# A change to a kernel

A Trainium2 kernel in raw Bass. Each change is traced through the code before it is run; then its result is given, and at the end why.

## The inputs

The reference program's inputs, by name, type and shape:

~~~text
x: float32 [16, 256, 256]
ctx_1024: float32 [16, 256, 256]
L0_xattn_gamma_media: float32 [256]
L0_xattn_beta_media: float32 [256]
L0_xattn_gamma_lat: float32 [256]
L0_xattn_beta_lat: float32 [256]
L0_xattn_Wq: float32 [256, 1024]
L0_xattn_bq: float32 [1024]
L0_xattn_Wkv: float32 [256, 2048]
L0_xattn_bkv: float32 [2048]
L0_xattn_Wo: float32 [1024, 256]
L0_xattn_bo: float32 [256]
L0_ffn_W1: float32 [1024, 256]
L0_ffn_b1: float32 [1024]
L0_ffn_W2: float32 [256, 1024]
L0_ffn_b2: float32 [256]
L0_ffn_scale: float32 []
L1_xattn_Wq_w: float32 [256, 256]
L1_xattn_Wq_b: float32 [256]
L1_xattn_Wk_w: float32 [256, 256]
L1_xattn_Wk_b: float32 [256]
L1_xattn_Wv_w: float32 [256, 256]
L1_xattn_Wv_b: float32 [256]
L1_ffn_Wg: float32 [8, 256, 256]
L1_ffn_Wu: float32 [8, 256, 256]
L1_ffn_Wd: float32 [8, 256, 256]
L1_ffn_Wr: float32 [256, 8]
L1_ffn_temperature: float32 [1]
~~~

## The kernel

This version passes the check below. Parts that the changes do not touch are left out, as marked.

~~~python
import concourse.bass as bass
from concourse import mybir
from contextlib import ExitStack
from dataclasses import dataclass
from typing import Any, Callable
F32 = mybir.dt.float32
F32R = mybir.dt.float32r
ACT = mybir.ActivationFunctionType
ALU = mybir.AluOpType
AX = mybir.AxisListType
P = 128
B = 16
S = 256
D = 256
ST = S // P
DC = D // P
EPS = 1e-5
def f32(ap):
    return ap.bitcast(F32)
# ... lines 20 to 24 left out
    def put(self, name, shape, dt=F32, raw=False, odd=None):
        size = 4
        for n in shape[1:]:
            size *= n
        if odd is not None:
            self.top = (self.top - 64 * odd + 127) // 128 * 128 + 64 * odd
        assert self.top + size <= self.end, (name, self.top + size - self.end)
        t = self.nc.alloc_sbuf_tensor_at(name, shape, dt, offset=self.top)
        r = self.nc.alloc_sbuf_tensor_at(name + "_raw", shape, F32, offset=self.top) if raw else None
        self.top += (size + 31) // 32 * 32
        return (r, t) if raw else t
# ... lines 36 to 63 left out
    def __init__(self, names, first, before=None, step=0, turn=None):
        self.names, self.first, self.before = names, first, before
# ... lines 66 to 68 left out
    def bank(self, i, banks):
        return (self.first + i) % banks
# ... lines 71 to 77 left out
def latent_attention(nc, ctx, mem, x, ctx_in, x1, g_media, b_media, g_lat, b_lat, Wq, bq, Wkv, bkv, Wo, bo):
    H = 8
    DH = Wq.shape[1] // H
    INNER = H * DH
    KT = 2 * ST
    SK = KT * P
    QSCALE = float(DH) ** -0.5
    RING = 4
    HALF = INNER // 2
# ... lines 87 to 122 left out
    last = Order(turn_fills(True, False) + [("O", H - 1)], tail_first, Order(loop_names, 0))
    def sem(name):
        return ctx.enter_context(nc.semaphore("a_" + name))
    of = mem.of
    low = of["small"]
    wvh, (raw_v, wvl) = of["w_values"].put("a_wvh", [P, DC, INNER], F32R, odd=0), of["w_values"].put(
        "a_wvl", [P, DC, INNER], F32R, raw=True, odd=0)
# ... lines 130 to 142 left out
    pr = of["scores"].put("a_pr", [P, 2, ST, SK])
# ... lines 144 to 149 left out
    bq_raw, bq_s = low.put("a_bq_raw", [P, H]), low.put("a_bq_s", [P, H])
# ... lines 151 to 154 left out
    veps, rstd = low.put("a_veps", [P, 3, ST]), low.put("a_rstd", [P, 3, ST])
    nmax, rsum, rinv = (low.put(n, [P, 2, ST]) for n in ("a_nmax", "a_rsum", "a_rinv"))
    ident, mhalf = of["low"].put("ident", [P, P]), of["low"].put("mhalf", [P, ST])
    def pb(name):
        return ctx.enter_context(nc.psum_tensor(name, [P, 512], F32))
    ring = [pb(f"ring{i}") for i in range(RING)]
    sim = [pb(f"sim{i}") for i in range(ST)]
    ps_c, ps_x = pb("ps_c"), pb("ps_x")
# ... lines 163 to 165 left out
    consts = sem("consts")
    w_hi, w_lo, bq_ready = sem("w_hi"), sem("w_lo"), sem("bq_ready")
    ring_full, ring_hi, ring_lo = sem("ring_full"), sem("ring_hi"), sem("ring_lo")
# ... lines 169 to 171 left out
    ln_ready, lnT_ready, aff_ready, kv_ready = sem("ln_ready"), sem("lnT_ready"), sem("aff_ready"), sem("kv_ready")
    kv_hi = sem("kv_hi")
    sim_full, max_ready, exp_done, inv_ready, prob_ready = (
        sem(n) for n in ("sim_full", "max_ready", "exp_done", "inv_ready", "prob_ready"))
# ... lines 176 to 186 left out
        tiles = {"V": (raw_v, wvh, wvl), "K": (raw_k, wkh, wkl), "Q": (raw_q, wqh, wql), "O": (raw_o, woh, wol)}[part[0]]
# ... lines 188 to 506 left out
        def product(out, parts, left_h, left_l, right_h, right_l):
            for n, part in enumerate(parts):
                lh, ll, rh, rl = left_h(part), left_l(part), right_h(part), right_l(part)
                nc.tensor.matmul(out, lh, rh, start=(n == 0), stop=False)
                nc.tensor.matmul(out, lh, rl, start=False, stop=False)
                last = nc.tensor.matmul(out, ll, rh, start=False, stop=(n == len(parts) - 1))
            return last
# ... lines 514 to 613 left out
    def fill_count(h, name):
        at = sum(len(last_slot(k)) for k in range(h))
        return last.at(at + last.names[at:].index(name)) + 1
    names = ("consts", "kv_ready", "x1_ready", "x1_out", "ring_full", "ring_lo", "sim_full", "exp_done", "wo_full", "took")
# ... lines 618 to 624 stand in the diff
    E = Wg.shape[0]
    NL = 4
    A4 = D // NL
    GOLDEN_CENTER = 1.0 / 2.718281828459045
# ... lines 629 to 635 stand in the diff
    of = {name: region if name == "low" else region.over() for name, region in mem.of.items()}
    def put(region, name, shape, dt=F32, raw=False, odd=None):
        return of[region].put("b_" + name, shape, dt, raw, odd)
# ... lines 639 to 644 left out
    zm_part, zm = put("low", "zm_part", [P, S], F32R), put("low", "zm", [P, S], F32R, odd=0)
    gr = put("low", "gr", [P, ST, P], F32R)
    ROWS = 32
# ... lines 648 to 662 stand in the diff
    gel = [put("inputs", "gel", [P, ST * S])[:]]
    pr = put("inputs", "pr", [P, ST, S])
    gel.append(pr[:].rearrange("p t s -> p (t s)"))
# ... lines 666 to 675 stand in the diff
    ct_raw = put("values0", "ct_raw", [P, DC, S])
    gt = put("values0", "gt", [P, ST, P], F32R, odd=1)
# ... lines 678 to 682 left out
    HOME = ["w_keys"] * 2 + ["scores"] * 2 + ["values1"] * 4
    weh, we_raw, wel = [], [], []
    for e in range(E):
        weh.append(put(HOME[e], f"weh{e}", [P, 3, DC, D], F32R, odd=1))
        raw, low = put(HOME[e], f"wel{e}", [P, 3, DC, D], F32R, raw=True, odd=1)
        we_raw.append(raw)
        wel.append(low)
    a_ring, a_sim, ps_c, ps_x = first.banks
    ring = [a_sim[0], a_sim[1], ps_c, a_ring[0]]
# ... lines 692 to 698 stand in the diff
    w1_in, w2_in, wqkv_in = sem("w1_in"), sem("w2_in"), sem("wqkv_in")
    expert_in = [sem(f"expert_in{e}") for e in range(E)]
# ... lines 701 to 706 stand in the diff
    full = of_each("full", [n for n in BANK if n not in ("Y0", "Y1")])
    hi = of_each("hi", [n for n in BANK if n not in ("G", "O")])
    lo = of_each("lo", list(BANK))
    x1_in, x1_biased, x2_ready, x2_biased = (sem(n) for n in ("x1_in", "x1_biased", "x2_ready", "x2_biased"))
    y_full = sem("y_full")
    ct_in, ct_hi, ct_lo = sem("ct_in"), sem("ct_hi"), sem("ct_lo")
    stats_ready, var_ready, rstd_ready, ln_ready, veps_ready = (
# ... lines 714 to 716 left out
    gel_ready, max_ready = sem("gel_ready"), sem("max_ready")
    gate_full, up_full, silu_done, he_ready, he_hi, he_lo, down_full, acc_ready = (
        sem(n) for n in ("gate_full", "up_full", "silu_done", "he_ready", "he_hi", "he_lo", "down_full", "acc_ready"))
    sig_ready, dist_ready, exps_ready, wts_ready = (
        sem(n) for n in ("sig_ready", "dist_ready", "exps_ready", "wts_ready"))
# ... lines 722 to 730 left out
    def halves(bank):
        return bank[:].rearrange("p (c d) -> p c d", c=2)
# ... lines 733 to 736 left out
    def behind(tile, half):
        at = half * W2ROW + D
# ... lines 739 to 741 left out
    def fixed_piece(n):
        if n < 2:
            return [w[:, n, :] for w in (w1_raw, w1h, w1l)]
        c = slice((n - 2) * HC // 2, (n - 1) * HC // 2)
# ... lines 746 to 752 stand in the diff
    out_t = out.rearrange("b (t p) d -> b p t d", p=P)
    ct_t = ctxT.rearrange("b (c p) s -> b p c s", p=P)
    def sync(sp):
# ... lines 756 to 758 left out
        def updates_of(n):
# ... lines 760 to 766 left out
            for i in range(NL):
                for part in range(2):
                    row = 2 * (NL + i) + 1
                    for z in range(2):
                        at = 32 * part + 16 * z + i
                        sp.dma_start(f32(up2[at:at + 16 - i:NL, i * A4:(i + 1) * A4]), f32(ev2[row:row + 1, part]))\
                            .then_inc(up_in, 16)
        def experts_in(e):
# ... lines 775 to 782 stand in the diff
            sp.dma_start(tinv[:], temp.to_broadcast([P, 1])).then_inc(small_in, 16)
            sp.dma_start(wr_raw[:], Wr.rearrange("(c p) e -> p c e", p=P)).then_inc(small_in, 16)
            sp.dma_start(w1_raw[:], W1T.rearrange("(c p) n -> p c n", p=P)).then_inc(w1_in, 16)
            sp.dma_start(w2_rows(w2_raw), W2T.rearrange("(c p) d -> p c d", p=P)).then_inc(w2_in, 16)
        def beside(h, done):
            if done == "begin":
                sp.wait_ge(first.sems["kv_ready"], 2 * B)
                sp.wait_ge(first.sems["x1_out"], 32)
                sp.dma_start(x1_s[:], x1_t[0]).then_inc(x1_in, 16)
                updates_of(0)
            if done == "input":
# ... lines 794 to 801 stand in the diff
                experts_in(0)
                experts_in(1)
                updates_of(1)
                sp.wait_ge(first.sems["sim_full"], B * E * ST)
                experts_in(2)
                sp.wait_ge(first.sems["ring_full"], first.fill_count(7, ("T", 7, 1)))
                experts_in(3)
                sp.dma_start(ct_raw[:], ct_t[1]).then_inc(ct_in, 16)
                sp.wait_ge(first.sems["ring_full"], first.fill_count(8, ("O", 7)))
# ... lines 811 to 828 left out
    def gpsimd(pool):
# ... lines 830 to 837 left out
        def bias_x1(n):
            pool.wait_ge(ln_ready["A"], n + 1)
            nc.gpsimd.tensor_tensor(x1_s[:], x1_s[:], b2_b[:].unsqueeze(1).to_broadcast([P, ST, D]), ALU.add)\
                .then_inc(x1_biased, 1)
        def bias_x2(n):
# ... lines 843 to 848 stand in the diff
                nc.gpsimd.tensor_copy(
                    od[:, :, 0:8 * NL].rearrange("p c (i z h) -> p c i z h", i=NL, h=2)[:, :, :, :, part],
                    f32(xt[:, :, 2:2 + 2 * NL:2]).unsqueeze(3).to_broadcast([P, DC, NL, NL]))
            for xt, w2 in ((xth, w2h), (xtl, w2l)):
                for half in range(2):
                    last = nc.gpsimd.tensor_copy(
# ... lines 855 to 860 stand in the diff
                    last = nc.gpsimd.memset(f32(zero), 0.0)
                last.then_inc(consts, 1)
# ... lines 863 to 870 left out
        def beside(h, done):
            if (h, done) == (0, "begin"):
                rstd_of(0, "A")
            if (h, done) == (0, "probs"):
                pool.wait_ge(w12_lo, 4)
                odd_rows(0)
# ... lines 877 to 883 stand in the diff
                bias_x1(1)
            if (h, done) == (7, "probs"):
                odd_rows(1)
# ... lines 887 to 898 stand in the diff
            sections_of(pool, turn)
        return Beside(early, beside, rest)
    def scalar(act):
        def fixed_high(n):
# ... lines 903 to 912 stand in the diff
            nc.scalar.activation(high, raw, ACT.Copy).then_inc(warm_hi, 1)
        def context_high(t):
            act.wait_ge(ct_in, t * 16 + 16)
            raw = gel[0].rearrange("p (c s) -> p c s", c=DC) if isinstance(t, int) and t == 0 else ct_raw[:]
            nc.scalar.activation(cth[:], raw, ACT.Copy).then_inc(ct_hi, 1)
# ... lines 918 to 924 left out
        def gelu_high(t, n):
            act.wait_ge(full["H", n], t + 1)
            if n >= 2:
                act.wait_ge(lo["H", n - 2], t + 1)
            cd = halves(bank(t, ("H", n)))
            for k in range(2):
                last = nc.scalar.activation(gel[n % 2][:, k * S:(k + 1) * S], cd[:, k, :], ACT.Gelu,
                                            bias=b1_s[:, 2 * n + k:2 * n + k + 1])
            last.then_inc(gel_ready, 1)
            act.wait_ge(gel_ready, t * (HC // 2) + n + 1)
            nc.scalar.activation(hh[:, 2 * n:2 * n + 2, 0:S], gel[n % 2].rearrange("p (c s) -> p c s", c=2),
                                 ACT.Copy).then_inc(hi["H", n], 1)
# ... lines 937 to 948 stand in the diff
            nc.scalar.activation(ev2[:, 0], ln[0:ROWS, 0, :].rearrange("p (a m) -> p m a", m=NL), ACT.Copy)\
                .then_inc(ev_hi, 1)
        def z_high(n):
            act.wait_ge(full["Z"], n + 1)
            nc.scalar.activation(zm_part[:], bank(n, "Z")[:, 0:S], ACT.Copy, scale=lmask[:, 0:1]).then_inc(hi["Z"], 1)
        def g_high(t, k):
            act.wait_ge(y_full, t * (ST + 1) + k + 1)
            src = bank(t, f"Y{k}")[:, D:W2ROW].unsqueeze(1).to_broadcast([P, 2, 16])
            nc.scalar.activation(gr[:, k, 0:64].rearrange("p (e z) -> p e z", e=2)[:, :, 0:16], src, ACT.Copy,
                                 scale=lscale[:, 0:1]).then_inc(hi[f"Y{k}"], 1)
        def gt_copy(t):
            act.wait_ge(full["G"], t + 1)
            nc.scalar.activation(gt[:].rearrange("p t q -> p (t q)"), bank(t, "G")[:, 0:S], ACT.Copy)\
                .then_inc(lo["G"], 1)
        def softmax_exps(t):
# ... lines 964 to 970 stand in the diff
            act.wait_ge(up_full, t * E)
            copy_high(t, "C", xch[:])
        def tanh_high(t):
            act.wait_ge(lo["R"], t + 1)
            nc.scalar.activation(sig[:], dist[:], ACT.Tanh, scale=thalf[:, 0:1]).then_inc(hi["R"], 1)
        def routing_exps(t):
            act.wait_ge(dist_ready, t + 1)
            nc.scalar.activation(wz[:], dist[:], ACT.Exp, scale=-1.0 / 0.1).then_inc(exps_ready, 1)
            nc.scalar.activation(fb[:], dist[:], ACT.Exp, scale=-1.0 / 0.3).then_inc(exps_ready, 1)
        def early(h):
            if h >= 4:
# ... lines 982 to 992 stand in the diff
                z_high(0)
            if (h, done) == (1, ("K", 3)):
                gelu_high(0, 0)
            if (h, done) == (1, ("O", 0)):
# ... lines 997 to 1023 stand in the diff
            if (h, done) == (6, ("O", 5)):
                copy_high(0, "T", hh[:, PT, 0:S])
# ... lines 1026 to 1037 left out
                tanh_high(0)
# ... lines 1039 to 1058 stand in the diff
                    for k in range(ST):
                        g_high(t, k)
                    gt_copy(t)
# ... lines 1062 to 1068 stand in the diff
                        expert_high(e, j)
                silu(i, 4)
# ... lines 1071 to 1099 stand in the diff
                    c_high(t)
                if more:
# ... lines 1102 to 1108 left out
    def vector(dve):
# ... lines 1110 to 1120 left out
        def norm_apply(n, w, src):
# ... lines 1122 to 1125 left out
            last.then_inc(ln_ready[w], 1)
        def fixed_low(n):
# ... lines 1128 to 1140 stand in the diff
            nc.vector.tensor_tensor(dl, raw, f32(dh), ALU.subtract).then_inc(warm_lo, 1)
        def context_low(t):
            dve.wait_ge(ct_hi, t + 1)
            raw = gel[0].rearrange("p (c s) -> p c s", c=DC) if isinstance(t, int) and t == 0 else ct_raw[:]
            nc.vector.tensor_tensor(ctl[:], raw, f32(cth[:]), ALU.subtract).then_inc(ct_lo, 1)
# ... lines 1146 to 1166 left out
        def gelu_low(t, n):
            dve.wait_ge(hi["H", n], t + 1)
            nc.vector.tensor_tensor(hl[:, 2 * n:2 * n + 2, 0:S], gel[n % 2].rearrange("p (c s) -> p c s", c=2),
                                    f32(hh[:, 2 * n:2 * n + 2, 0:S]), ALU.subtract).then_inc(lo["H", n], 1)
# ... lines 1171 to 1183 stand in the diff
            nc.vector.tensor_tensor(ev2[:, 1], ln[0:ROWS, 0, :].rearrange("p (a m) -> p m a", m=NL), f32(ev2[:, 0]),
                                    ALU.subtract).then_inc(ev_lo, 1)
        def z_low(n):
            dve.wait_ge(hi["Z"], n + 1)
# ... lines 1188 to 1204 left out
            dve.wait_ge(x2_ready, t + 1)
# ... lines 1206 to 1212 stand in the diff
        def third_residual(t):
            dve.wait_ge(full["O"], t + 1)
            dve.wait_ge(x2_biased, t + 1)
            dve.wait_ge(lo["S"], t + 1)
            cd = halves(bank(t, "O"))
# ... lines 1218 to 1279 left out
        def early(h):
            if h >= 4:
                fixed_low(h - 4)
            if h == 7:
                dve.wait_ge(small_in, 16 * 8)
                dve.wait_ge(first.sems["consts"], 1)
                nc.vector.reciprocal(tinv[:], tinv[:]).then_inc(w_ready, 1)
                nc.vector.tensor_reduce(lmask[:], ident[:, 0:8 * NL].rearrange("p (n z h) -> p n z h", z=2, h=2)[:, :, 1, :],
                                        AX.XY, ALU.add).then_inc(w_ready, 1)
                dve.wait_ge(w_ready, 2)
# ... lines 1290 to 1295 stand in the diff
                dve.sem_inc(acc_ready, 2)
# ... lines 1297 to 1307 left out
            if (h, done) == (1, ("O", 0)):
# ... lines 1309 to 1340 stand in the diff
                maxima(0)
# ... lines 1342 to 1364 left out
        def rest():
            def turn(t, chain, more, warm):
# ... lines 1367 to 1370 left out
                for n in range(HC // 2):
                    if chain:
                        gelu_low(t, n)
# ... lines 1374 to 1389 stand in the diff
                weigh(i, 1)
                hidden(i, 3)
                if chain:
                    second_residual(t)
# ... lines 1394 to 1405 stand in the diff
                    norm_stats(t + 1, "A", x1_s)
                if chain:
# ... lines 1408 to 1421 stand in the diff
                hidden_low(i, 5)
                if more:
                    even_low(t + 1)
# ... lines 1425 to 1433 stand in the diff
                if more:
# ... lines 1435 to 1443 stand in the diff
                hidden(i, 7)
# ... lines 1445 to 1460 left out
    def tensor(pe):
        def product(out, parts, left_h, left_l, right_h, right_l, more=False):
            for n, part in enumerate(parts):
                lh, ll, rh, rl = left_h(part), left_l(part), right_h(part), right_l(part)
                nc.tensor.matmul(out, lh, rh, start=(n == 0), stop=False)
                nc.tensor.matmul(out, lh, rl, start=False, stop=False)
                last = nc.tensor.matmul(out, ll, rh, start=False, stop=(n == len(parts) - 1 and not more))
            return last
# ... lines 1469 to 1495 left out
        def g_fill(t):
            for k in range(ST):
                pe.wait_ge(lo[f"Y{k}"], t + 1)
                last = nc.tensor.transpose(bank(t, "G")[:, k * P:(k + 1) * P], f32(gr[:, k, :]), ident[:])
            last.then_inc(full["G"], 1)
        def y_update(t):
            pe.wait_ge(lo["G"], t + 1)
            for k in range(ST):
# ... lines 1504 to 1530 stand in the diff
            cd = halves(bank(t, "T"))
# ... lines 1532 to 1535 left out
        def o_fill(t):
            pe.wait_ge(lo["T"], t + 1)
            cd = halves(bank(t, "O"))
# ... lines 1539 to 1577 left out
        def beside(h, done):
# ... lines 1579 to 1603 left out
            if (h, done) == (3, ("O", 2)):
                pe.wait_ge(first.sems["exp_done"], ((B - 1) * E + 4) * ST + 1)
                g_fill(0)
            if (h, done) == (3, ("T", 3, 1)):
# ... lines 1608 to 1625 stand in the diff
                s_fill(0)
            if (h, done) == (6, ("O", 5)):
# ... lines 1628 to 1646 left out
        def rest():
            pe.wait_ge(first.sems["x1_ready"], B)
            def turn(t, chain, more, warm):
# ... lines 1650 to 1678 left out
                up(i, 3)
# ... lines 1680 to 1686 stand in the diff
                gate(i, 4)
                if chain:
                    pe.wait_ge(x2_ready, t + 1)
                    transposed(t, "B")
                up(i, 4)
# ... lines 1692 to 1703 stand in the diff
                split(6)
# ... lines 1705 to 1733 left out
        mem = Memory(nc)
        first = latent_attention(nc, ctx, mem, x, ctx_in, x1, *a_args)
# ... lines 1736 to 1762 left out
def kernel(x, ctx_1024, L0_xattn_gamma_media, L0_xattn_beta_media, L0_xattn_gamma_lat, L0_xattn_beta_lat, L0_xattn_Wq,
# ... lines 1764 to 1769 left out
    def arr(a):
        return np.asarray(a)
    def cols(a):
        return arr(a).reshape(-1, P).T
    def row(a):
        return arr(a).reshape(1, -1)
    group_a = dict(
        g_media=cols(L0_xattn_gamma_media), b_media=cols(L0_xattn_beta_media), g_lat=cols(L0_xattn_gamma_lat),
        b_lat=cols(L0_xattn_beta_lat), Wq=arr(L0_xattn_Wq), bq=cols(L0_xattn_bq), Wkv=arr(L0_xattn_Wkv),
# ... lines 1779 to 1785 stand in the diff
    nc = bacc.Bacc("TRN2", target_bir_lowering=False, num_devices=1, dynamic_dma_scratch_size=1024)
# ... lines 1787 to 1792 left out
    x1 = nc.dram_tensor("x1_between", (B, S, D), F32, kind="Internal").ap()
# ... lines 1794 to 1796 left out
~~~

## The check

Each version is built for the chip and then run in the instruction-level simulator with its race detector on. The run must end, and the outputs must be finite and agree with the reference within bounds. A version can fail by a data race, a semaphore race, a deadlock, NaN or inf, wrong values, a read of memory that it has not written, or a refusal by the build. The simulator fills memory that was never written with NaN and refuses most reads of bytes that still belong to an earlier tile.

## Change 1, to the kernel above

~~~diff
--- before.py
+++ after.py
@@ -618,7 +618,7 @@
     sems = dict(zip(names, (consts, kv_ready, x1_ready, x1_out, ring_full, ring_lo, sim_full, exp_done, wo_full, took)))
     return FirstHalf(sync, gpsimd, scalar, vector, tensor, ident, mhalf, (ring, sim, ps_c, ps_x), sems, fill_count)
 W2ROW = D + 16
-def ffn_attention_experts(nc, ctx, mem, first, x1, ctxT, out, W1T, b1, W2T, b2, scale, WqT, bq, WkT, bk, WvT, bv, Wg, Wu,
+def ffn_attention_experts(nc, ctx, mem, first, x1, ctxT, out, W1T, b1, W2T, b2, scale, Wq, bq, Wk, bk, WvT, bv, Wg, Wu,
                           Wd, Wr, temp):
     HID = W1T.shape[1]
     HC = HID // P
@@ -629,7 +629,7 @@
     GOLDEN_LOWER = 0.5 - 0.2876820724517809
     GOLDEN_UPPER = 0.5
     QSCALE = float(D) ** -0.5
-    BANK = {("H", 0): 0, ("H", 1): 1, ("H", 2): 2, ("H", 3): 3, "Y0": 0, "Y1": 1, "G": 2, "K": 3, "V": 2, "B": 0,
+    BANK = {("H", 0): 0, ("H", 1): 1, ("H", 2): 2, ("H", 3): 3, "Y0": 0, "Y1": 1, "G": 2, "V": 2, "B": 0,
             "Q": 1, "S": 3, "T": 0, "A": 2, "O": 1, "C": 3, "Z": 2, "R": 0}
     def sem(name):
         return ctx.enter_context(nc.semaphore("b_" + name))
@@ -648,15 +648,16 @@
     ev1 = put("low", "ev1", [ROWS, 2, D], F32R)
     ev2 = put("low", "ev2", [ROWS, 2, NL, A4], F32R)
     b2_b, bv_b = put("low", "b2_b", [P, D]), put("low", "bv_b", [P, D])
-    b1_s, bq_s, bk_s, bq_raw = put("low", "b1_s", [P, HC]), put("low", "bq_s", [P, DC]), put("low", "bk_s", [P, DC]), \
-        put("low", "bq_raw", [P, DC])
+    b1_s = put("low", "b1_s", [P, HC])
+    bqk_raw, bqk = put("low", "bqk_raw", [P, 2, DC]), put("low", "bqk", [P, 2, DC, 2], F32R)
+    sums, shift = put("low", "sums", [P, 3]), put("low", "shift", [P, 1])
     factors = put("low", "factors", [P, 4])
     lscale, lmask, tinv, thalf = (factors[:, n:n + 1] for n in range(4))
     wr, wr_raw = put("low", "wr", [P, DC, 2, E], F32R), put("low", "wr_raw", [P, DC, E])
     index = put("low", "index", [P, E])
     stats, mv = put("low", "stats", [P, ST, 6]), put("low", "mv", [P, ST, 2])
-    rows = put("low", "rows", [P, 9, ST])
-    veps, rstd, nmax, rsum, rinv, wsum, fsum, none_in, some_in = (rows[:, n, :] for n in range(9))
+    rows = put("low", "rows", [P, 11, ST])
+    veps, rstd, nmax, rsum, rinv, wsum, fsum, none_in, some_in, row_shift, peak = (rows[:, n, :] for n in range(11))
     ident, mhalf = first.ident, first.mhalf
     x1_s, ln = put("inputs", "x1_s", [P, ST, D]), put("inputs", "ln", [P, ST, D])
     xth, xtl = (put("inputs", n, [P, DC, S], F32R, odd=0) for n in ("xth", "xtl"))
@@ -666,10 +667,16 @@
     x2_s = put("inputs", "x2_s", [P, ST, D])
     HROW = S + 16
     hh, hl = (put("w_values", n, [P, HC, HROW], F32R, odd=0) for n in ("hh", "hl"))
-    Q, K, V, PT = (slice(n, n + 3, 2) for n in (0, 1, 4, 5))
-    wqkvh, (wqkv_raw, wqkvl) = put("w_queries", "wqkvh", [P, 3, DC, D], F32R, odd=1), put(
-        "w_queries", "wqkvl", [P, 3, DC, D], F32R, raw=True, odd=1)
-    cth, ctl = (put("w_queries", n, [P, DC, S], F32R, odd=0) for n in ("cth", "ctl"))
+    Q, V, PT = (slice(n, n + 3, 2) for n in (1, 4, 5))
+    mh, (wk_raw, ml) = put("w_queries", "mh", [P, DC, D], F32R, odd=1), put("w_queries", "ml", [P, DC, D], F32R, raw=True,
+                                                                        odd=1)
+    wvh, (wv_raw, wvl) = put("w_queries", "wvh", [P, DC, D], F32R, odd=1), put(
+        "w_queries", "wvl", [P, DC, D], F32R, raw=True, odd=1)
+    cth, (wq_raw, ctl) = put("w_queries", "cth", [P, DC, S], F32R, odd=0), put(
+        "w_queries", "ctl", [P, DC, S], F32R, raw=True, odd=0)
+    once = {"K": (wk_raw, mh, ml), "Q": (wq_raw, cth, ctl), "V": (wv_raw, wvh, wvl)}
+    bk_wide = put("w_queries", "bk_wide", [P, DC, 2, P], F32R)
+    v_b = put("w_queries", "v_b", [P, D])
     xch, xcl = (put("values0", n, [P, DC, S], F32R, odd=0) for n in ("xch", "xcl"))
     act_e = put("values0", "act_e", [P, 2, 2 * S])
     acc = put("values0", "acc", [P, ST, D])
@@ -692,7 +699,7 @@
     ps_g, ps_u = a_ring[1], a_ring[2]
     ps_d = [a_ring[3], ps_x]
     OWN = {("H", 0): ps_c, ("H", 1): ps_x, ("H", 2): ps_c, ("H", 3): ps_x, "Y0": ps_c, "Y1": ps_x, "A": ps_c, "Z": ps_c,
-           "K": ps_c, "B": ps_x, "V": ps_c, "Q": ps_x, "S": ps_c, "T": ps_x, "O": ps_x, "G": a_sim[0]}
+           "M": ps_c, "UV": ps_x, "B": ps_x, "V": ps_c, "Q": ps_x, "S": ps_c, "T": ps_x, "O": ps_x, "G": a_sim[0]}
     def bank(n, name):
         return OWN[name] if isinstance(n, int) and n == 0 and name in OWN else ring[BANK[name]]
     small_in = sem("small_in")
@@ -701,6 +708,8 @@
     warm_hi, warm_lo = sem("warm_hi"), sem("warm_lo")
     w12_hi, w12_lo, w_misc, w_ready = sem("w12_hi"), sem("w12_lo"), sem("w_misc"), sem("w_ready")
     wqkv_hi, wqkv_lo = sem("wqkv_hi"), sem("wqkv_lo")
+    m_full, uv_step = sem("m_full"), sem("uv_step")
+    shift_in, shift_ready, peak_step = sem("shift_in"), sem("shift_ready"), sem("peak_step")
     consts = sem("consts")
     def of_each(what, names):
         return {n: sem(f"{what}_{n if isinstance(n, str) else n[0] + str(n[1])}") for n in names}
@@ -746,7 +755,7 @@
         return [w2_rows(w)[:, c, :] for w in (w2_raw, w2h, w2l)]
     def expert_piece(e, j):
         return [w[e][:, j].rearrange("p c d -> p (c d)") for w in (we_raw, weh, wel)]
-    WARM_AT = {2: 0, 3: 1, 4: 2, 5: 3, 6: 4, 7: 5}
+    WARM_AT = {2: 0, 3: 1, 4: 2, 5: 2, 6: 3, 7: 4}
     def warm_in(slot):
         return [e for e, s in WARM_AT.items() if s == slot]
     x1_t = x1.rearrange("b (t p) d -> b p t d", p=P)
@@ -775,8 +784,8 @@
             for j, w in enumerate((Wg[e], Wu[e], Wd[e])):
                 sp.dma_start(we_raw[e][:, j], w.rearrange("(c p) d -> p c d", p=P)).then_inc(expert_in[e], 16)
         def early(h):
-            for dst, src in ((b1_s, b1), (bq_raw, bq), (bk_s, bk)):
-                sp.dma_start(dst[:], src).then_inc(small_in, 16)
+            for dst, src in ((b1_s[:], b1), (bqk_raw[:, 0, :], bq), (bqk_raw[:, 1, :], bk)):
+                sp.dma_start(dst, src).then_inc(small_in, 16)
             for dst, src in ((b2_b, b2), (bv_b, bv)):
                 sp.dma_start(dst[:], src.to_broadcast([P, D])).then_inc(small_in, 16)
             sp.dma_start(lscale[:], scale.to_broadcast([P, 1])).then_inc(small_in, 16)
@@ -794,8 +803,8 @@
                 take(lo["H", 2], 1)
                 sp.dma_start(gel[0].rearrange("p (c s) -> p c s", c=DC), ct_t[0]).then_inc(ct_in, 16)
                 sp.wait_ge(first.sems["ring_full"], first.fill_count(2, ("Q", 3)))
-                for j, w in enumerate((WqT, WkT, WvT)):
-                    sp.dma_start(wqkv_raw[:, j], w.rearrange("(c p) d -> p c d", p=P)).then_inc(wqkv_in, 16)
+                for name, w in (("K", Wk), ("Q", Wq), ("V", WvT)):
+                    sp.dma_start(once[name][0][:], w.rearrange("(c p) d -> p c d", p=P)).then_inc(wqkv_in, 16)
                 take(x2_ready, 1)
                 sp.dma_start(x1_s[:], x1_t[1]).then_inc(x1_in, 16)
                 sp.wait_ge(first.sems["ring_full"], first.fill_count(5, ("K", 7)))
@@ -843,6 +852,10 @@
             pool.wait_ge(ln_ready["B"], n + 1)
             nc.gpsimd.tensor_tensor(x2_s[:], x2_s[:], bv_b[:].unsqueeze(1).to_broadcast([P, ST, D]),
                                     ALU.add).then_inc(x2_biased, 1)
+        def row_shifts(n):
+            pool.wait_ge(ln_ready["B"], n + 1)
+            nc.gpsimd.tensor_tensor(pr[:], ln[:], v_b[:].unsqueeze(1).to_broadcast([P, ST, D]), ALU.mult)\
+                .then_inc(shift_in, 1)
         def odd_rows(n):
             take(lo["A"], n + 1)
             for part, xt in enumerate((xth, xtl)):
@@ -855,6 +868,11 @@
                         behind(w2, half),
                         f32(xt[:, half, 2 + 2 * NL:2 + 4 * NL:2]).unsqueeze(1).to_broadcast([P, NL, NL]))
             last.then_inc(od_ready, 1)
+        def expert_low(e):
+            for j in range(3):
+                pool.wait_ge(warm_hi, 3 * e + j + 1)
+                raw, dh, dl = expert_piece(e, j)
+                nc.gpsimd.tensor_tensor(dl, raw, f32(dh), ALU.subtract).then_inc(warm_lo, 1)
         def early(h):
             if h == 0:
                 for zero in (w2_gaps(w2h), w2_gaps(w2l)):
@@ -877,7 +895,14 @@
                 bias_x1(0)
             if (h, done) == (4, "begin"):
                 rstd_of(0, "B")
+            if (h, done) == (3, "probs"):
+                pool.wait_ge(first.sems["ring_full"], first.fill_count(2, ("Q", 3)))
+                pool.wait_ge(w_ready, 5)
+                nc.gpsimd.tensor_copy(bk_wide[:], f32(bqk[:, 1]).unsqueeze(3).to_broadcast([P, DC, 2, P]))\
+                    .then_inc(consts, 1)
             if (h, done) == (4, "probs"):
+                pool.wait_ge(uv_step, 2)
+                row_shifts(0)
                 bias_x2(0)
                 rstd_of(1, "A")
             if (h, done) == (5, "probs"):
@@ -887,12 +912,22 @@
                 rstd_of(0, "C")
         def rest():
             def turn(t, chain, more, warm):
+                if warm:
+                    pool.wait_ge(warm_lo, 6)
+                    for e in (2, 3, 4, 5):
+                        expert_low(e)
                 if chain:
                     rstd_of(t, "B")
+                    row_shifts(t)
                     bias_x2(t)
+                if warm:
+                    expert_low(6)
                 if more:
                     rstd_of(t + 1, "A")
                     bias_x1(t + 1)
+                if warm:
+                    expert_low(7)
+                if more:
                     odd_rows(t + 1)
                 if chain:
                     rstd_of(t, "C")
@@ -903,10 +938,19 @@
             act.wait_ge(w1_in if n < 2 else w2_in, 16)
             raw, high, _ = fixed_piece(n)
             nc.scalar.activation(high, raw, ACT.Copy).then_inc(w12_hi, 1)
-        def attention_weight_high(j):
+        def attention_weight_high(name):
             act.wait_ge(wqkv_in, 3 * 16)
-            nc.scalar.activation(wqkvh[:, j], wqkv_raw[:, j], ACT.Copy, scale=QSCALE if j == 0 else 1.0)\
-                .then_inc(wqkv_hi, 1)
+            raw, high, _ = once[name]
+            nc.scalar.activation(high[:], raw[:], ACT.Copy).then_inc(wqkv_hi, 1)
+        def folded_high():
+            act.wait_ge(m_full, 2)
+            nc.scalar.activation(mh[:], halves(OWN["M"]), ACT.Copy, scale=QSCALE).then_inc(wqkv_hi, 1)
+        def row_shift_sums(t):
+            act.wait_ge(shift_in, t + 1)
+            for k in range(ST):
+                last = nc.scalar.activation(pr[:, k, :], pr[:, k, :], ACT.Identity, bias=shift[:, 0:1],
+                                            accum_out=row_shift[:, k:k + 1])
+            last.then_inc(shift_ready, 1)
         def expert_high(e, j):
             act.wait_ge(expert_in[e], 3 * 16)
             raw, high, _ = expert_piece(e, j)
@@ -937,12 +981,13 @@
         def copy_high(n, name, dst):
             act.wait_ge(full[name], n + 1)
             nc.scalar.activation(dst, halves(bank(n, name)), ACT.Copy).then_inc(hi[name], 1)
-        def biased_high(t, name, at, bias):
-            act.wait_ge(full[name], t + 1)
-            cd = halves(bank(t, name))
+        def queries_high(t):
+            act.wait_ge(full["Q"], t + 1)
+            cd = halves(bank(t, "Q"))
             for k in range(DC):
-                last = nc.scalar.activation(hh[:, at.start + 2 * k, 0:S], cd[:, k, :], ACT.Identity, bias=bias[:, k:k + 1])
-            last.then_inc(hi[name], 1)
+                last = nc.scalar.activation(hh[:, Q.start + 2 * k, 0:S], cd[:, k, :], ACT.Identity,
+                                            bias=sums[:, 1 + k:2 + k])
+            last.then_inc(hi["Q"], 1)
         def even_high(n):
             act.wait_ge(ln_ready["A"], n + 1)
             nc.scalar.activation(ev1[:, 0, :], ln[0:ROWS, 0, :], ACT.Copy)
@@ -964,7 +1009,7 @@
             act.wait_ge(max_ready, t + 1)
             cd = halves(bank(t, "S"))
             for k in range(ST):
-                last = nc.scalar.activation(pr[:, k, :], cd[:, k, :], ACT.Exp, bias=nmax[:, k:k + 1],
+                last = nc.scalar.activation(pr[:, k, :], cd[:, k, :], ACT.Exp, bias=peak[:, k:k + 1],
                                             accum_out=rsum[:, k:k + 1])
             last.then_inc(hi["S"], 1)
         def c_high(t):
@@ -982,11 +1027,11 @@
                 fixed_high(h - 4)
             if h == 7:
                 act.wait_ge(small_in, 16 * 8)
-                nc.scalar.activation(bq_s[:], bq_raw[:], ACT.Copy, scale=QSCALE).then_inc(w_misc, 1)
+                nc.scalar.activation(bqk[:, :, :, 0], bqk_raw[:], ACT.Copy).then_inc(w_misc, 1)
                 nc.scalar.activation(wr[:, :, 0, :], wr_raw[:], ACT.Copy).then_inc(w_misc, 1)
         def beside(h, done):
             if (h, done) == (0, ("V", 5)):
-                act.wait_ge(w_ready, 5)
+                act.wait_ge(w_ready, 6)
                 even_high(0)
                 copy_high(0, "A", xth[:])
             if (h, done) == (0, ("T", 0, 1)):
@@ -997,27 +1042,28 @@
                 gelu_high(0, 1)
             if (h, done) == (1, ("T", 1, 1)):
                 gelu_high(0, 2)
-            if (h, done) == (2, "begin"):
+            if (h, done) == (2, ("K", 4)):
                 gelu_high(0, 3)
-            if (h, done) == (2, ("T", 2, 1)):
-                context_high(0)
             if (h, done) == (3, "exps"):
-                attention_weight_high(1)
+                attention_weight_high("K")
                 g_high(0, 0)
                 g_high(0, 1)
             if (h, done) == (3, ("O", 2)):
                 gt_copy(0)
             if (h, done) == (3, ("T", 3, 1)):
-                attention_weight_high(2)
-                attention_weight_high(0)
+                attention_weight_high("Q")
+                attention_weight_high("V")
             if (h, done) == (4, ("K", 6)):
-                biased_high(0, "K", K, bk_s)
+                folded_high()
+                context_high(0)
             if (h, done) == (4, ("O", 3)):
                 copy_high(0, "B", xth[:])
             if (h, done) == (4, ("T", 4, 1)):
                 copy_high(0, "V", hh[:, V, 0:S])
             if (h, done) == (5, "exps"):
-                biased_high(0, "Q", Q, bq_s)
+                act.wait_ge(uv_step, 2)
+                row_shift_sums(0)
+                queries_high(0)
                 even_high(1)
             if (h, done) == (5, ("T", 5, 1)):
                 softmax_exps(0)
@@ -1039,20 +1085,26 @@
         def rest():
             def turn(t, chain, more, warm):
                 i = t - 1
+                for e in warm_in(0) if warm else ():
+                    for j in range(3):
+                        expert_high(e, j)
                 silu(i, 1)
                 routing_exps(i)
                 hidden_high(i, 1)
                 if chain:
-                    for n in range(HC // 2):
-                        gelu_high(t, n)
-                for e in warm_in(0) if warm else ():
+                    gelu_high(t, 0)
+                    gelu_high(t, 1)
+                for e in warm_in(1) if warm else ():
                     for j in range(3):
                         expert_high(e, j)
+                if chain:
+                    gelu_high(t, 2)
+                    gelu_high(t, 3)
                 silu(i, 2)
                 if chain:
                     context_high(t)
                 hidden_high(i, 2)
-                for e in warm_in(1) if warm else ():
+                for e in warm_in(2) if warm else ():
                     for j in range(3):
                         expert_high(e, j)
                 if chain:
@@ -1062,7 +1114,6 @@
                 silu(i, 3)
                 hidden_high(i, 3)
                 if chain:
-                    biased_high(t, "K", K, bk_s)
                     copy_high(t, "V", hh[:, V, 0:S])
                 for e in warm_in(2) if warm else ():
                     for j in range(3):
@@ -1071,29 +1122,24 @@
                 if chain:
                     copy_high(t, "B", xth[:])
                 hidden_high(i, 4)
-                for e in warm_in(3) if warm else ():
+                for e in warm_in(4) if warm else ():
                     for j in range(3):
                         expert_high(e, j)
                 if chain:
-                    biased_high(t, "Q", Q, bq_s)
+                    queries_high(t)
+                    row_shift_sums(t)
                 silu(i, 5)
                 if more:
                     even_high(t + 1)
                 hidden_high(i, 5)
                 if chain:
                     softmax_exps(t)
-                for e in warm_in(4) if warm else ():
-                    for j in range(3):
-                        expert_high(e, j)
                 silu(i, 6)
                 if chain:
                     copy_high(t, "T", hh[:, PT, 0:S])
                 if more:
                     copy_high(t + 1, "A", xth[:])
                 hidden_high(i, 6)
-                for e in warm_in(5) if warm else ():
-                    for j in range(3):
-                        expert_high(e, j)
                 silu(i, 7)
                 hidden_high(i, 7)
                 if chain:
@@ -1128,13 +1174,22 @@
             dve.wait_ge(w12_hi, n + 1)
             raw, high, low = fixed_piece(n)
             nc.vector.tensor_tensor(low, raw, f32(high), ALU.subtract).then_inc(w12_lo, 1)
-        def attention_weight_low(j, done):
+        def attention_weight_low(name, done):
             dve.wait_ge(wqkv_hi, done)
-            raw, dh, dl = (w[:, j].rearrange("p c d -> p (c d)") for w in (wqkv_raw, wqkvh, wqkvl))
-            if j == 0:
-                nc.vector.scalar_tensor_tensor(dl, raw, QSCALE, f32(dh), ALU.mult, ALU.subtract).then_inc(wqkv_lo, 1)
-            else:
-                nc.vector.tensor_tensor(dl, raw, f32(dh), ALU.subtract).then_inc(wqkv_lo, 1)
+            raw, high, low = once[name]
+            nc.vector.tensor_tensor(low[:], raw[:], f32(high[:]), ALU.subtract).then_inc(wqkv_lo, 1)
+        def folded_biases():
+            dve.wait_ge(m_full, 1)
+            nc.vector.tensor_scalar(v_b[:], OWN["UV"][:, 0:D], QSCALE, None, ALU.mult)
+            nc.vector.tensor_reduce(sums[:], OWN["UV"][:, D:D + 6].rearrange("p (n z) -> p n z", z=2), AX.X, ALU.add)\
+                .then_inc(uv_step, 1)
+            dve.wait_ge(uv_step, 1)
+            nc.vector.tensor_scalar(shift[:], sums[:, 0:1], QSCALE / D, None, ALU.mult)
+            nc.vector.tensor_scalar(sums[:, 1:3], sums[:, 1:3], QSCALE, None, ALU.mult).then_inc(uv_step, 1)
+        def folded_low():
+            dve.wait_ge(wqkv_hi, 4)
+            nc.vector.scalar_tensor_tensor(ml[:], halves(OWN["M"]), QSCALE, f32(mh[:]), ALU.mult, ALU.subtract)\
+                .then_inc(wqkv_lo, 1)
         def expert_low(e, j):
             dve.wait_ge(warm_hi, 3 * e + j + 1)
             raw, dh, dl = expert_piece(e, j)
@@ -1171,13 +1226,13 @@
         def copy_low(n, name, dl, dh):
             dve.wait_ge(hi[name], n + 1)
             nc.vector.tensor_tensor(dl, halves(bank(n, name)), f32(dh), ALU.subtract).then_inc(lo[name], 1)
-        def biased_low(t, name, at, bias):
-            dve.wait_ge(hi[name], t + 1)
-            cd = halves(bank(t, name))
+        def queries_low(t):
+            dve.wait_ge(hi["Q"], t + 1)
+            cd = halves(bank(t, "Q"))
             for k in range(DC):
-                last = nc.vector.scalar_tensor_tensor(hl[:, at.start + 2 * k, 0:S], cd[:, k, :], bias[:, k:k + 1],
-                                                      f32(hh[:, at.start + 2 * k, 0:S]), ALU.add, ALU.subtract)
-            last.then_inc(lo[name], 1)
+                last = nc.vector.scalar_tensor_tensor(hl[:, Q.start + 2 * k, 0:S], cd[:, k, :], sums[:, 1 + k:2 + k],
+                                                      f32(hh[:, Q.start + 2 * k, 0:S]), ALU.add, ALU.subtract)
+            last.then_inc(lo["Q"], 1)
         def even_low(n):
             dve.wait_ge(ev_hi, n + 1)
             nc.vector.tensor_tensor(ev1[:, 1, :], ln[0:ROWS, 0, :], f32(ev1[:, 0, :]), ALU.subtract)
@@ -1206,7 +1261,13 @@
         def maxima(t):
             dve.wait_ge(full["S"], t + 1)
             nc.vector.tensor_reduce(nmax[:], halves(bank(t, "S")), AX.X, ALU.max, negate=True)\
-                .then_inc(max_ready, 1)
+                .then_inc(peak_step, 1)
+            dve.wait_ge(peak_step, t + 1)
+            dve.wait_ge(shift_ready, t + 1)
+            for k in range(ST):
+                last = nc.vector.scalar_tensor_tensor(peak[:, k:k + 1], nmax[:, k:k + 1], row_shift[:, k:k + 1],
+                                                      row_shift[:, k:k + 1], ALU.subtract, ALU.add)
+            last.then_inc(max_ready, 1)
         def inverses(t):
             dve.wait_ge(hi["S"], t + 1)
             nc.vector.reciprocal(rinv[:], rsum[:]).then_inc(lo["S"], 1)
@@ -1290,6 +1351,8 @@
                 nc.vector.tensor_scalar(thalf[:], tinv[:], 0.5, None, ALU.mult).then_inc(w_ready, 1)
                 nc.vector.tensor_tensor(lmask[:], lmask[:], lscale[:], ALU.mult).then_inc(w_ready, 1)
                 dve.wait_ge(w_misc, 2)
+                nc.vector.tensor_tensor(bqk[:, :, :, 1], bqk_raw[:], f32(bqk[:, :, :, 0]), ALU.subtract)\
+                    .then_inc(w_ready, 1)
                 nc.vector.tensor_tensor(wr[:, :, 1, :], wr_raw[:], f32(wr[:, :, 0, :]), ALU.subtract).then_inc(w_ready, 1)
         def beside(h, done):
             if (h, done) == (0, "begin"):
@@ -1309,32 +1372,33 @@
                 gelu_low(0, 1)
             if (h, done) == (1, ("T", 1, 1)):
                 gelu_low(0, 2)
-            if (h, done) == (2, "begin"):
+            if (h, done) == (2, ("K", 4)):
                 gelu_low(0, 3)
-            if (h, done) == (2, ("T", 2, 1)):
-                context_low(0)
             if (h, done) == (3, "maxima"):
-                attention_weight_low(1, 1)
+                attention_weight_low("K", 1)
                 g_low(0, 0)
                 g_low(0, 1)
             if (h, done) == (3, ("T", 3, 1)):
-                attention_weight_low(2, 2)
-                attention_weight_low(0, 3)
+                attention_weight_low("Q", 2)
+                attention_weight_low("V", 3)
             if (h, done) == (4, "begin"):
                 second_residual(0)
                 norm_stats(0, "B", x2_s)
             if (h, done) == (4, ("K", 6)):
                 norm_apply(0, "B", x2_s)
-                biased_low(0, "K", K, bk_s)
+                folded_biases()
+                folded_low()
+                context_low(0)
             if (h, done) == (4, ("O", 3)):
                 dve.wait_ge(x1_in, 32)
                 norm_stats(1, "A", x1_s)
                 copy_low(0, "B", xtl[:], xth[:])
             if (h, done) == (4, ("T", 4, 1)):
+                dve.wait_ge(shift_in, 1)
                 norm_apply(1, "A", x1_s)
                 copy_low(0, "V", hl[:, V, 0:S], hh[:, V, 0:S])
             if (h, done) == (5, "maxima"):
-                biased_low(0, "Q", Q, bq_s)
+                queries_low(0)
             if (h, done) == (5, ("K", 7)):
                 even_low(1)
             if (h, done) == (5, ("T", 5, 1)):
@@ -1374,16 +1438,10 @@
                     if n + 1 < 4:
                         routing(i, n + 1)
                 weigh(i, 0)
-                for e in warm_in(0) if warm else ():
-                    for j in range(3):
-                        expert_low(e, j)
                 hidden(i, 2)
                 if chain:
                     context_low(t)
                 hidden_low(i, 2)
-                for e in warm_in(1) if warm else ():
-                    for j in range(3):
-                        expert_low(e, j)
                 if chain:
                     for k in range(ST):
                         g_low(t, k)
@@ -1394,12 +1452,8 @@
                     norm_stats(t, "B", x2_s)
                 hidden_low(i, 3)
                 if chain:
-                    biased_low(t, "K", K, bk_s)
                     norm_apply(t, "B", x2_s)
                     copy_low(t, "V", hl[:, V, 0:S], hh[:, V, 0:S])
-                for e in warm_in(2) if warm else ():
-                    for j in range(3):
-                        expert_low(e, j)
                 weigh(i, 2)
                 if more:
                     dve.wait_ge(x1_in, t * 16 + 32)
@@ -1408,14 +1462,12 @@
                     copy_low(t, "B", xtl[:], xth[:])
                 hidden(i, 4)
                 if more:
+                    dve.wait_ge(shift_in, t + 1)
                     norm_apply(t + 1, "A", x1_s)
                 hidden_low(i, 4)
-                for e in warm_in(3) if warm else ():
-                    for j in range(3):
-                        expert_low(e, j)
                 weigh(i, 3)
                 if chain:
-                    biased_low(t, "Q", Q, bq_s)
+                    queries_low(t)
                 hidden(i, 5)
                 if chain:
                     maxima(t)
@@ -1425,9 +1477,6 @@
                 if chain:
                     inverses(t)
                 weigh(i, 4)
-                for e in warm_in(4) if warm else ():
-                    for j in range(3):
-                        expert_low(e, j)
                 hidden(i, 6)
                 if chain:
                     copy_low(t, "T", hl[:, PT, 0:S], hh[:, PT, 0:S])
@@ -1435,9 +1484,6 @@
                     copy_low(t + 1, "A", xtl[:], xth[:])
                 hidden_low(i, 6)
                 weigh(i, 5)
-                for e in warm_in(5) if warm else ():
-                    for j in range(3):
-                        expert_low(e, j)
                 if chain:
                     third_residual(t)
                     norm_stats(t, "C", x2_s)
@@ -1504,27 +1550,43 @@
                 last = nc.tensor.matmul(bank(t, f"Y{k}")[:, 0:D], gt[:, k, :], up2[:], start=False, stop=True,
                                         skip_group_check=True)
             last.then_inc(y_full, 1)
-        def qk_fill(t, name):
-            w, (rh, rl) = (0, (xth, xtl)) if name == "Q" else (1, (cth, ctl))
-            cd = halves(bank(t, name))
+        def fold():
+            v, sums_at = OWN["UV"][:, 0:D], OWN["UV"][:, D:D + 6]
+            product(v, range(DC), lambda c: bk_wide[:, c, 0, :], lambda c: bk_wide[:, c, 1, :], lambda c: cth[:, c, :],
+                    lambda c: ctl[:, c, :])
+            for n in range(3):
+                for c in range(DC):
+                    for z, w in enumerate((mh, ml)):
+                        st = bk_wide[:, c, z, :] if n == 0 else w[:, c, (n - 1) * P:n * P]
+                        last = nc.tensor.matmul(sums_at[:, 2 * n:2 * n + 2], st, bqk[:, 0, c, :],
+                                                start=(c == 0 and z == 0), stop=(c == DC - 1 and z == 1))
+            last.then_inc(m_full, 1)
+            cd = halves(OWN["M"])
             for k in range(DC):
                 cols = slice(k * P, (k + 1) * P)
-                last = product(cd[:, k, :], range(DC), lambda c: wqkvh[:, w, c, cols], lambda c: wqkvl[:, w, c, cols],
-                               lambda c: rh[:, c, :], lambda c: rl[:, c, :])
-            last.then_inc(full[name], 1)
+                last = product(cd[:, k, :], range(DC), lambda c: cth[:, c, cols], lambda c: ctl[:, c, cols],
+                               lambda c: mh[:, c, :], lambda c: ml[:, c, :])
+            last.then_inc(m_full, 1)
+        def q_fill(t):
+            cd = halves(bank(t, "Q"))
+            for k in range(DC):
+                cols = slice(k * P, (k + 1) * P)
+                last = product(cd[:, k, :], range(DC), lambda c: mh[:, c, cols], lambda c: ml[:, c, cols],
+                               lambda c: xth[:, c, :], lambda c: xtl[:, c, :])
+            last.then_inc(full["Q"], 1)
         def v_fill(t):
             cd = halves(bank(t, "V"))
             for k in range(ST):
                 q = slice(k * P, (k + 1) * P)
                 last = product(cd[:, k, :], range(DC), lambda c: cth[:, c, q], lambda c: ctl[:, c, q],
-                               lambda c: wqkvh[:, 2, c, :], lambda c: wqkvl[:, 2, c, :])
+                               lambda c: wvh[:, c, :], lambda c: wvl[:, c, :])
             last.then_inc(full["V"], 1)
         def s_fill(t):
             cd = halves(bank(t, "S"))
             for k in range(ST):
                 q = slice(k * P, (k + 1) * P)
                 last = product(cd[:, k, :], range(DC), lambda c: hh[:, Q.start + 2 * c, q], lambda c: hl[:, Q.start + 2 * c, q],
-                               lambda c: hh[:, K.start + 2 * c, 0:S], lambda c: hl[:, K.start + 2 * c, 0:S])
+                               lambda c: cth[:, c, :], lambda c: ctl[:, c, :])
             last.then_inc(full["S"], 1)
         def t_fill(t):
             pe.wait_ge(hi["S"], t + 1)
@@ -1608,18 +1670,19 @@
                 y_update(0)
             if (h, done) == (4, ("K", 6)):
                 pe.wait_ge(x2_ready, 1)
-                pe.wait_ge(ct_lo, 1)
-                pe.wait_ge(wqkv_lo, 1)
-                qk_fill(0, "K")
+                pe.wait_ge(wqkv_lo, 3)
+                pe.wait_ge(consts, 3)
+                fold()
             if (h, done) == (4, ("O", 3)):
+                pe.wait_ge(uv_step, 1)
                 transposed(0, "B")
             if (h, done) == (4, ("T", 4, 1)):
-                pe.wait_ge(lo["K"], 1)
-                pe.wait_ge(wqkv_lo, 3)
+                pe.wait_ge(wqkv_lo, 4)
+                pe.wait_ge(ct_lo, 1)
                 v_fill(0)
             if (h, done) == (5, "scores"):
                 pe.wait_ge(lo["B"], 1)
-                qk_fill(0, "Q")
+                q_fill(0)
             if (h, done) == (5, ("O", 4)):
                 pe.wait_ge(lo["V"], 1)
                 pe.wait_ge(lo["Q"], 1)
@@ -1680,7 +1743,6 @@
                 if chain:
                     y_update(t)
                     pe.wait_ge(ct_lo, t + 1)
-                    qk_fill(t, "K")
                     v_fill(t)
                 down(i, 2)
                 split(4)
@@ -1692,12 +1754,11 @@
                 down(i, 3)
                 if chain:
                     pe.wait_ge(lo["B"], t + 1)
-                    qk_fill(t, "Q")
+                    q_fill(t)
                 split(5)
                 gate(i, 5)
                 up(i, 5)
                 if chain:
-                    pe.wait_ge(lo["K"], t + 1)
                     pe.wait_ge(lo["Q"], t + 1)
                     s_fill(t)
                 down(i, 4)
@@ -1779,7 +1840,7 @@
         bkv=arr(L0_xattn_bkv).reshape(2, -1, P).transpose(2, 0, 1), Wo=arr(L0_xattn_Wo), bo=row(L0_xattn_bo))
     group_b = dict(
         W1T=arr(L0_ffn_W1).T, b1=cols(L0_ffn_b1), W2T=arr(L0_ffn_W2).T, b2=row(L0_ffn_b2), scale=row(L0_ffn_scale),
-        WqT=arr(L1_xattn_Wq_w).T, bq1=cols(L1_xattn_Wq_b), WkT=arr(L1_xattn_Wk_w).T, bk1=cols(L1_xattn_Wk_b),
+        Wq1=arr(L1_xattn_Wq_w), bq1=cols(L1_xattn_Wq_b), Wk1=arr(L1_xattn_Wk_w), bk1=cols(L1_xattn_Wk_b),
         WvT=arr(L1_xattn_Wv_w).T, bv1=row(L1_xattn_Wv_b), Wg=arr(L1_ffn_Wg), Wu=arr(L1_ffn_Wu), Wd=arr(L1_ffn_Wd),
         Wr=arr(L1_ffn_Wr), temp=row(L1_ffn_temperature))
     tokens = dict(x=arr(x), ctx_in=arr(ctx_1024), ctxT=arr(ctx_1024).transpose(0, 2, 1))
~~~

### Trace

1. The diff in order.
 - Signature and `BANK`: Wq and Wk arrive untransposed, and "K" is gone.
 - Tiles: `bqk`, `sums`, `shift`, `row_shift` and `peak` in `low`; `mh/ml`, `wvh/wvl`, `cth/ctl` (also Wq), `bk_wide` and `v_b` in `w_queries`.
 - `OWN`: "M" on ps_c, "UV" on ps_x. New semaphores `m_full`, `uv_step`, `shift_in`, `shift_ready`, `peak_step`.
 - `WARM_AT` becomes `{2: 0, 3: 1, 4: 2, 5: 2, 6: 3, 7: 4}`.
 - Loads through `once`.
 - gpsimd: `row_shifts`, `bk_wide`, `expert_low` for experts 2 to 7.
 - scalar: `folded_high`, `row_shift_sums`, `queries_high`, and moved `warm_in` loops.
 - vector: `folded_biases`, `folded_low`, new `maxima`; its `warm_in` loops go.
 - tensor: `fold` and `q_fill` replace `qk_fill`.

2. Space. Old `w_queries`: 2*3*2*256*4 = 12288 B plus 4096 B for the context, 16384 B. New: six tiles of 2048 B, `bk_wide` 2048 B and `v_b` 1024 B, 15360 B plus small alignment. `low` gains 32 B: four 32-byte tiles for three, and `rows` grows from 72 to 88 B, both padded to 96. Growth is small.

3. Does the fold compute the right product? `product(cd[:, k, :], ..., cth[:, c, cols], ..., mh[:, c, :])` contracts the output rows of Wq and Wk, giving M over (query input, key input). `q_fill` contracts M with x, and `s_fill` contracts that with the raw context. The sums give bk·bq and Wk^T bq; the latter is added in `queries_high` after QSCALE. The dropped bk term is constant along a score row, so softmax cancels it. `peak` is (nmax - row_shift) + row_shift, nmax up to rounding. The algebra holds.

4. PSUM flags in `fold`. The v group ends before the three sums groups start in the same bank. The PSUM page of the Trainium skill says that a first matmul clears bits, not data, so v at columns 0 to 255 stays. Each sums group finishes its four matmuls before the next opens. No partial sum is lost.

5. Are ps_x and ps_c reused safely? `folded_biases` waits `m_full` 1, and its last UV read increments `uv_step` to 1; `transposed(0, "B")` waits `uv_step` 1. M is read by ACT, then by DVE after `wqkv_hi` 4, then `v_fill` waits `wqkv_lo` 4. PE enters after `x2_ready` 1. Closed.

6. `cth/ctl` hold Wq, then context 0. `folded_high` waits `m_full` 2, after the last matmul that reads Wq, and `context_high(0)` follows it on ACT; `context_low` waits `ct_hi`. The readers are done first. `mh` is overwritten after the same wait.

7. Counts. `w_ready` is raised by reciprocal, lmask, thalf, lmask product, `bqk` low and `wr` low: 6, matching `act.wait_ge(w_ready, 6)`; Pool needs 5 for `bqk`. `small_in`: 3+2+1+1+1 = 8 transfers, matching 16*8. `consts` 3 for PE needs one increment on a left-out line besides the two printed, so that count is not decided here.

8. `pr` and `ln`. Pool writes `pr` after `ln_ready["B"]`, which DVE raises after `gelu_low(t, 3)`, the last read of `gel[1]`. ACT waits `shift_in`, DVE waits `shift_ready` before `peak`, and ACT waits `max_ready` before `softmax_exps` rewrites `pr`. `ln` is rewritten by `norm_apply(t + 1, "A")` after `shift_in` t+1. Ordered.

9. Now the warm turn on ACT, read with the context lines. At the top stands `warm_in(0)`: expert 2. After `gelu_high(t, 1)` stands `warm_in(1)`: expert 3. After `hidden_high(i, 2)` the line changed from `warm_in(1)` to `warm_in(2)`: experts 4 and 5. After `copy_high(t, "V", ...)` the unchanged context line is again `for e in warm_in(2) if warm else ():`, followed by `expert_high(e, j)` and `silu(i, 4)`: experts 4 and 5 a second time. After `hidden_high(i, 4)` the loop went from 3 to `warm_in(4)`: expert 7. The loops for 4 and 5 were removed. No printed loop names slot 3, so expert 6 is not converted by any of them.

10. What do the counts do? Experts 0 and 1 leave `warm_hi` at 6. Expert 2 ends at 9, 3 at 12, 4 at 15, 5 at 18, then 4 again at 21, 5 again at 24, and 7 at 27. Pool's `expert_low(6)` waits `3 * e + j + 1` = 19, 20, 21, met by the second pass over expert 4; `expert_low(7)` waits 22 to 24, met by the second pass over expert 5. Nothing hangs there, but the counts no longer stand for the named expert.

11. What does the second pass touch? `raw` is `we_raw[e]`, put with `raw=True` at the same offset as `wel[e]`. First pass: ACT writes `weh[4]` and `warm_hi` reaches 13 to 15; Pool then does `tensor_tensor(dl, raw, f32(dh), ALU.subtract)`, reading `weh[4]` and overwriting `wel[4]`. Second pass: ACT reads those bytes as raw and writes `weh[4]` again. `expert_high` waits only `expert_in[e]` at 48, long met. Is there a path from Pool's `warm_lo` to this ACT point? The waits before it come through `hidden_high(i, 3)`, whose expert is earlier, and `full["V"]`; the printed PE order puts `v_fill` before `split(4)` and `gate(i, 4)`, which need the low part of expert 4. Pool's own later work, `rstd_of(t, "B")` and `row_shifts(t)`, reaches ACT first at `copy_high(t, "B")` and `row_shift_sums(t)`, further down. So ACT's read of `wel[4]` and write of `weh[4]` stand unordered with Pool's write and read.

12. Could ACT's pass be ordered against PE instead? `gate(i, 4)` reads `weh[4]` once the first conversion and Pool's low part are counted; the second write raises only `warm_hi`, which by then counts something else. A second unordered pair follows.

13. Expert 6: Pool computes `wel[6]` from a `weh[6]` that the printed loops do not write in this kernel half; the region overlays older data. That would give wrong values or a refused read, but it comes later, after `rstd_of(t, "B")`, `row_shifts` and `bias_x2` on Pool.

14. Weighing. The fold closes on its waits. The repeated `warm_in(2)` conflicts with Pool's in-place subtraction on every schedule, as an ordering gap, and stands earlier in the program than the unconverted expert 6. The forecast is a data race on `wel[4]`/`weh[4]`, with wrong values next should the race not be reported.

Verdict before the run: it fails with a data race (chance of passing: 4 in 100).

### Result

The version read memory that it had not written, or went out of bounds.

~~~text
RuntimeError: Attempt to read data for sbuf tensor b_wel4_raw_181 (id: 138) accessed memory that's potentially conflicting with
  - b_wel4_180 (line 32, 
~~~

## Trying a fix

Steps 9 and 11 found this fault: the refused `b_wel4_raw_181` read, conflicting with `b_wel4_180`, is the second `warm_in(2)` pass. The message is cut after "line 32". The repair must give that loop slot 3, which also converts expert 6.

~~~diff
--- before.py
+++ after.py
@@ -1116,5 +1116,5 @@
                 if chain:
                     copy_high(t, "V", hh[:, V, 0:S])
-                for e in warm_in(2) if warm else ():
+                for e in warm_in(3) if warm else ():
                     for j in range(3):
                         expert_high(e, j)
~~~

Each expert from 2 to 7 is now converted once, in order: `warm_hi` runs 9, 12, 15, 18, 21, 24, which are the counts that Pool's `expert_low` awaits. Pool converts expert 6 after `rstd_of(t, "B")` and `bias_x2(t)`, none of which needs expert 6, so no cycle shows. The remaining risk is a later fault in a left-out wait or in the folded path, hidden by the early stop. A pass is likely. Chance of passing: 88 in 100.

The patched version passed the check.

The run confirms that naming slot 3 in that one loop is enough for the check; the patched version was not run on a chip. It cures the fault: experts 4 and 5 are converted once, and expert 6 gets its conversion. No wait is added, and no overlap or part of the change is given up. The printed lines show no other place that has to be mended.

## Why change 1 failed

The rule is the check's own: most reads of bytes that now belong to another tile are refused. It decides the case because Pool's `tensor_tensor(dl, raw, f32(dh), ALU.subtract)` needs only the first pass and writes `wel[4]` over the raw bytes, which the repeat then reads as `we_raw[4]`. Before the change each slot had one loop, which protected the raw bytes.

A chip would be harmed (not run): `weh[4]` could be overwritten with rounded residuals, and `weh[6]` is never converted by a printed loop although `expert_low(6)` uses it.

The trace in hindsight. Steps 9 to 11 reached the lines at fault, and the counts in step 10 recount correctly (27 increments where 24 were due). The error is in step 14, "conflicts with Pool's in-place subtraction on every schedule, as an ordering gap", which took the gap for the first report. Step 11 had already written that `raw` is "put with `raw=True` at the same offset as `wel[e]`", and the check names the refusal of such a read as a failure of its own. Step 11 also leaned on waits inside `hidden_high`, whose body is not printed.

The second fault, expert 6 unconverted (step 13), was never reported by a run; it is absent from the patched version, whose slot-3 loop converts that expert.

To carry over. When a slot table such as `WARM_AT` is renumbered, list which expert each remaining loop converts, unchanged context lines included. Where a raw tile and its result share an offset, a repeated conversion reads bytes that have passed to the other tile, and that refusal can be what the check reports rather than a race.
